# A change to a kernel

A Trainium2 kernel in raw Bass. Each change is traced through the code before it is run; then its result is given, and at the end why.

## The inputs

From the reference program:

~~~python
kernel_name = 'mk_sandwich_d1_jaxref_r2_48c96b'
~~~

The reference program's inputs, by name, type and shape:

~~~text
L0_attn_r: float32 [8, 2048, 512]
L0_attn_B_re: float32 [64]
L0_attn_B_im: float32 [64]
L0_attn_C_re: float32 [512, 64]
L0_attn_C_im: float32 [512, 64]
L0_attn_P_re: float32 [64]
L0_attn_P_im: float32 [64]
L0_attn_Q_re: float32 [64]
L0_attn_Q_im: float32 [64]
L0_attn_diag_re: float32 [64]
L0_attn_diag_im: float32 [64]
L0_attn_step: float32 [1]
L0_attn_D: float32 [1]
L0_ffn_wf: float32 [512, 512]
L0_ffn_uf: float32 [512, 512]
L0_ffn_bf: float32 [512]
L0_ffn_wi: float32 [512, 512]
L0_ffn_ui: float32 [512, 512]
L0_ffn_bi: float32 [512]
L0_ffn_wc: float32 [512, 512]
L0_ffn_uc: float32 [512, 512]
L0_ffn_bc: float32 [512]
L0_ffn_wo: float32 [512, 512]
L0_ffn_uo: float32 [512, 512]
L0_ffn_bo: float32 [512]
L0_ffn_in_c: float32 [512]
~~~

## The kernel

This version passes the check below. Parts that the changes do not touch are left out, as marked.

~~~python
import math
import numpy as np
import concourse.bass as bass
from concourse import mybir
from contextlib import ExitStack
F32 = mybir.dt.float32
F16 = mybir.dt.float16
I32 = mybir.dt.int32
ALU = mybir.AluOpType
ACT = mybir.ActivationFunctionType
AX = mybir.AxisListType
L, B, H, N = 2048, 8, 512, 64
NK = 16
G = 32
NG = H // G
EPS = 1e-5
WORDS = 53000
# ... lines 18 to 23 left out
SM_COS = SM_BO + 512
SM_SIN = SM_COS + 16
SM_ID = SM_SIN + 16
SM_DM = SM_ID + 128
SM_ONE = SM_DM + 64
# ... lines 29 to 34 left out
class Queue:
    def __init__(self):
        self.items = []
    def add(self, fn, wait=(), inc=None, by=1):
        self.items.append((fn, list(wait), inc, by))
        if inc is None:
            return None
        inc.n += by
        return (inc, inc.n)
    def hold(self, wait):
        self.items.append((None, list(wait), None, 0))
    def play(self, eng):
        seen = {}
        for fn, wait, inc, by in self.items:
            for t in wait:
# ... lines 50 to 52 left out
                if seen.get(s, 0) < v:
                    eng.wait_ge(s.handle, v)
# ... lines 55 to 58 left out
            if inc is not None:
                ins.then_inc(inc.handle, by)
def s4_lstm_program(nc, x, xr, xg, wts, cst, small, four, out):
    ctx = ExitStack()
    with ctx:
        big = ctx.enter_context(nc.sbuf_tensor("big", [128, WORDS], F32))
        bank = [ctx.enter_context(nc.psum_tensor(f"bank{i}", [128, 512], F32)) for i in range(8)]
        kpad = nc.dram_tensor("kpad", (H, 256), F32, kind="Internal")
        yd = nc.dram_tensor("yd", (NG, 128, NK, B, G), F32, kind="Internal").ap()
        wd = nc.dram_tensor("wd", (8, 128, 2, 4, 512), F16, kind="Internal").ap()
        pe, act, dve, pool, sp = (Queue() for _ in range(5))
        sems = []
        def sem(name):
            s = Sem(ctx.enter_context(nc.semaphore(name)))
            sems.append(s)
            return s
        top = [0]
        def take(n):
            a = top[0]
            top[0] += n
            assert top[0] <= WORDS, top[0]
            return big[:, a:a + n]
        def copy(e, o, i):
            return e.tensor_copy(o, i)
        def bc(ap, n):
            return ap.unsqueeze(2).to_broadcast([128, ap.shape[1], n])
        def bm(ap, n):
            return ap.unsqueeze(1).to_broadcast([128, n, ap.shape[1]])
        sm = take(SM_END)
        invS = take(4)
        ident = sm[:, SM_ID:SM_ID + 128]
        one = sm[:, SM_ONE:SM_ONE + 128]
        mhalf = sm[:, SM_MH:SM_MH + 1]
        s_sm = sem("s_sm")
        t_sm = sp.add(lambda e: e.dma_start(sm, small), inc=s_sm, by=16)
        keep = top[0]
        Cst = take(512)
        Ak = take(7 * 128).rearrange("p (k n) -> p k n", k=7)
        RT = take(128)
        Gm = take(128)
        mv = take(256).rearrange("p (t s) -> p t s", s=2)
        M, T, u, X, Y = [None] * 2, [None] * 2, [None] * 3, [None] * 2, [None] * 2
        def chans(n):
            return take(n * 256).rearrange("p (k h b) -> p k h b", k=n, h=G)
# ... lines 103 to 112 stand in the diff
        mx = take(8)
        scl = take(16).rearrange("p (r n) -> p r n", r=2)
        top[0] = conv0
        s_cst, s_four, s_kp = sem("s_cst"), sem("s_four"), sem("s_kp")
        s_dv, s_pl, s_ac, s_pe = sem("s_dv"), sem("s_pl"), sem("s_ac"), sem("s_pe")
        s_x = [sem(f"s_x{i}") for i in range(3)]
# ... lines 119 to 131 stand in the diff
        waste = take(512)
        xv = xr.rearrange("b k s h -> k s b h")
        t_x, t_stat = {}, {}
        def load_x(k):
# ... lines 136 to 143 stand in the diff
        def P(fn, *wait):
            return pool.add(fn, wait=[(s_pl, s_pl.n), *wait], inc=s_pl)
        def tt(o, a, b, op):
            return lambda e: e.tensor_tensor(o, a, b, op)
        def ts(o, a, s1, op0, s2=None, op1=None):
            if op1 is None:
                return lambda e: e.tensor_scalar(o, a, s1, None, op0)
            return lambda e: e.tensor_scalar(o, a, s1, s2, op0, op1)
        PB = sm[:, SM_PB:SM_PB + 520].rearrange("p (r n) -> p r n", r=8)
        Lr, Li, Br, Bi, Pr, Pi, Qr, Qi = (PB[:, r, :] for r in range(8))
        rr = [rowt[:, r, :] for r in range(24)]
        col = lambda r: r[:, 64:65]
        row = lambda r: r[:, 0:64]
        cosl = sm[:, SM_COS:SM_COS + 16]
        sinl = sm[:, SM_SIN:SM_SIN + 16]
        dmod = sm[:, SM_DM:SM_DM + 64]
        MUL, ADD, SUB = ALU.mult, ALU.add, ALU.subtract
# ... lines 161 to 169 left out
        HPr, HPi, HQr, HQi, LHr, LHi, QBr, QBi, QPr, QPi, Tr, Ti = rr[7:19]
# ... lines 171 to 179 left out
        def cmul(E_, orr, oi, ar, ai, br_, bi_, w1, w2):
            E_(tt(w1, ar, br_, MUL))
            E_(tt(w2, ai, bi_, MUL))
            E_(tt(orr, w1, w2, SUB))
            E_(tt(w1, ar, bi_, MUL))
            E_(tt(w2, ai, br_, MUL))
            return E_(tt(oi, w1, w2, ADD))
# ... lines 187 to 220 left out
        D(ts(w2, dmod, sg[7], MUL))
        D(tt(ei, w2, w1, SUB))
        E0 = EE[0][:, 0, :]
        D(lambda e: copy(e, E0[0:64, 0:64], er[0:64, :]))
        D(lambda e: e.tensor_scalar(E0[0:64, 64:128], ei[0:64, :], -1.0, None, MUL))
# ... lines 226 to 249 stand in the diff
            t = D(tt(dr, bc(cosl, 64), bm(nLr, 16), MUL))
            t = A(lambda e: e.activation(q1, dr, ACT.Square), t)
            D(tt(q2, bc(cosl, 64), bm(row(Li), 16), MUL))
            t2_ = D(tt(di, bc(s2, 64), q2, SUB))
            t = A(lambda e: e.activation(q3, di, ACT.Square), t2_)
            freq["sq"] = t
        def rec():
# ... lines 257 to 279 stand in the diff
            D(tt(n1, n1, n2, ADD))
            D(lambda e: e.reciprocal(n1, n1))
            D(tt(n2, k10r, k11r, MUL))
            D(tt(n3, k10i, k11i, MUL))
            D(tt(n2, n2, n3, ADD))
            D(tt(kr, n2, n1, MUL))
            D(tt(n2, k10i, k11r, MUL))
# ... lines 287 to 326 stand in the diff
        NB = 5
        t_aggr, t_mv = {}, {}
        def stats(k):
            i = k % 2
            for b in range(NB):
                t = dve.add(lambda e, b=b: e.bn_stats(st6[:, i, b, :], xt[k % 3][:, b, :]), wait=[t_x[k], t_aggr.get(k - 2)], inc=s_dv)
            for b in range(NB, 8):
                A(lambda e, b=b: e.activation(waste, xt[k % 3][:, b, :], ACT.Copy, accum_out=sums[:, i, 0, b - NB:b - NB + 1]), t_x[k])
            A(lambda e: e.activation(sums[:, i, 1, 0:8 - NB], sums[:, i, 0, 0:8 - NB], ACT.Copy, scale=-1.0 / H))
            A(lambda e: e.activation(mvk[:, k, NB:8, 0], sums[:, i, 0, 0:8 - NB], ACT.Copy, scale=1.0 / H))
            for b in range(NB, 8):
                ta = A(lambda e, b=b: e.activation(waste, xt[k % 3][:, b, :], ACT.Square, bias=sums[:, i, 1, b - NB:b - NB + 1],
                                                   accum_out=sums[:, i, 2, b - NB:b - NB + 1]))
            t_stat[k] = [t, ta]
            ta = A(lambda e: e.activation(mvk[:, k, NB:8, 1], sums[:, i, 2, 0:8 - NB], ACT.Copy, scale=1.0 / H))
            for b in range(NB):
# ... lines 343 to 377 stand in the diff
                VW(ts(invS[:, g:g + 1], scl[:, 0, g:g + 1], 2.0 ** -13, MUL))
                t_w[g, "s"] = VW(lambda e: e.reciprocal(scl[:, 1, g:g + 1], invS[:, g:g + 1]))
            def cut():
# ... lines 381 to 392 stand in the diff
        s_un, s_st, s_xe, s_mm, s_me, s_cv, s_gl, s_u0 = (sem(n) for n in ("s_un", "s_st", "s_xe", "s_mm", "s_me", "s_cv", "s_gl", "s_n0"))
        t_u, t_un, t_T, t_cv, t_gl, t_xe, t_me, t_y = {}, {}, {}, {}, {}, {}, {}, {}
# ... lines 395 to 401 stand in the diff
            src = bass.AP(kpad, g * G * 256, [[1, 128], [256, G], [1, 128]])
            t_T[g] = sp.add(lambda e: e.dma_start(T[g % 2], src), wait=[*w, freq["kp"]], inc=s_T[g % 2], by=16)
# ... lines 404 to 412 stand in the diff
        def state(g, k):
# ... lines 414 to 424 stand in the diff
        def outm(g, i):
            k, h0, h1 = pieces[i]
            n = n_mm[0]
            n_mm[0] += 1
            Mg = M[g % 2]
            w = 1 if k < 0 else 2 ** k
            lo = 0 if k < 0 else w
            o = bM[n % 2][:, 0:(h1 - h0) * w].rearrange("p (h t) -> p h t", t=w)
            if k < 0:
# ... lines 434 to 440 stand in the diff
        def conv(g, j):
# ... lines 442 to 448 stand in the diff
                t_cv.setdefault(g, []).append(t)
            if j % 2:
                h0 = 2 * j - 2
                w = [t] + ([t_y[g - 2]] if g >= 2 else [])
                oy = Y[g % 2].rearrange("p k b h -> p (k b) h")[:, :, h0:h0 + 4]
                t_cb[n_bank[0]] = t_gl[g] = act.add(
                    lambda e: e.activation(oy, bk[:, :].rearrange("p (h c) -> p c h", h=4), ACT.Gelu), wait=w, inc=s_gl)
                n_bank[0] += 1
# ... lines 457 to 516 stand in the diff
        inv = [invS[:, g:g + 1] for g in range(4)]
        bias = sm[:, SM_BIAS:SM_BIAS + 12].rearrange("p (g m) -> p g m", g=3)
        in_c = sm[:, SM_INC:SM_INC + 4]
        bo = sm[:, SM_BO:SM_BO + 512]
        bG = [(bank[0], bank[1]), (bank[2], bank[3])]
        bT, bH = bank[4:6], bank[6:8]
        s_xl = [sem(f"s_xl{i}") for i in range(R1)]
        s_yl = [sem(f"s_yl{i}") for i in range(2)]
        s_o = [sem(f"s_o{i}") for i in range(2)]
        (s_pr, s_tp, s_hi, s_lo, s_gm, s_ga, s_c, s_b0, s_hm, s_hd, s_th, s_hv, s_rs) = (
            sem(n) for n in ("s_pr", "s_tp", "s_hi", "s_lo", "s_gm", "s_ga", "s_c", "s_b0", "s_hm", "s_hd", "s_th", "s_hv", "s_rs"))
        t_xl, t_yl, t_x1, t_x2, t_tp, t_hi, t_lo, t_y2 = {}, {}, {}, {}, {}, {}, {}, {}
        t_h, t_hres = {}, {}
        n_t = [0]
        t_tb = {}
        def load_unit(q):
            j = q // 4
# ... lines 534 to 544 stand in the diff
            return pool.add(tt(v, v, mhalf, ALU.pow), wait=[t], inc=s_rs)
        t_r1, t_r2 = {}, {}
        def V1(fn, *w):
            return dve.add(fn, wait=[(s_pr, s_pr.n), *w], inc=s_pr)
        def prep_stat(q, c, bi, n):
            st, k = stt_[n % 4], 2 * q + c
            V1(lambda e: e.bn_stats(st[:, 0:6], yt[k % 2][:, :, bi, :]), t_yl[k], t_r2.get(n - 4))
            t_r1[n] = rsqrt(st[:, 7:8], V1(lambda e: e.bn_aggr(st[:, 6:8], st[:, 0:6])))
        def prep_add(q, c, bi, n):
            i, k, st, x2k = 2 * q + bi, 2 * q + c, stt_[n % 4], x2[n % 2]
# ... lines 555 to 560 left out
        def prep_norm(q, c, bi, n):
            i, st = 2 * q + bi, stt_[n % 4]
            t_x2[n] = V1(ts(x2[n % 2], x1[i % R1][:, c, :], st[:, 6:7], SUB, st[:, 7:8], MUL), t_r2[n])
        def prep_turn(q, c, bi, n):
            i = 2 * q + bi
            bk, x2k, dst = bT[n % 2], x2[n % 2], x2T[i % R]
            for kt in range(4):
                t = pe.add(lambda e, kt=kt: e.transpose(bk[:, kt * 128:(kt + 1) * 128], x2k[:, kt * 128:(kt + 1) * 128], ident),
                           wait=[t_x2[n], t_lo.get(n - 2)], inc=s_tp if kt == 3 else None)
# ... lines 570 to 572 left out
            th = act.add(lambda e: e.activation(hi, ps, ACT.Copy), wait=[t, t_h.get(i - R)], inc=s_hi)
            t_lo[n] = t_lo[i, c, "x"] = dve.add(tt(lo, ps, hi, SUB), wait=[th], inc=s_lo)
        parts = [(0, 0), (0, 1), (1, 0)]
        t_c, t_ga, t_cg = {}, {}, {}
        def xpart(i, m):
            src, b = x2T[i % R], i % 8
            bk = bG[m % 2]
            w = [t_lo[i, 0, "x"], t_lo[i, 1, "x"], *t_ga.get((i * 4 + m) - 2, [])]
            for g in range(3):
                o = bk[g // 2][:, (g % 2) * 256:(g % 2) * 256 + 256]
                for n, (kt, (lw, lx)) in enumerate((kt, p) for kt in range(4) for p in parts):
                    last = b == 0 and n == 11
                    t = pe.add(lambda e, g=g, o=o, kt=kt, lw=lw, lx=lx, n=n, last=last: e.matmul(
                        o, W[2 * g][:, lw, kt, m * 128:(m + 1) * 128], src[:, lx, kt, :],
                        start=(n == 0 and g != 1), stop=last, skip_group_check=True),
                        wait=[*w, t_W[2 * g]], inc=s_gm if last else None)
                if b == 0:
                    t_cg[i, m, g] = t
        def cpart(i, m):
            src = cb[(i - 1) % 2]
            bk = bG[m % 2]
            for g in range(3):
                o = bk[g // 2][:, (g % 2) * 256:(g % 2) * 256 + 256]
                for n, (kt, (lw, lx)) in enumerate((kt, p) for kt in range(4) for p in parts):
                    t = pe.add(lambda e, g=g, o=o, kt=kt, lw=lw, lx=lx, n=n: e.matmul(
                        o, W[2 * g + 1][:, lw, kt, m * 128:(m + 1) * 128], src[:, lx, kt, :],
                        start=False, stop=(n == 11), skip_group_check=True),
                        wait=[t_c[i - 1, kt], t_W[2 * g + 1]], inc=s_gm if n == 11 else None)
# ... lines 601 to 622 left out
        t_b0 = None
        def first_bias():
            D2 = lambda fn, *w: dve.add(fn, wait=[(s_b0, s_b0.n), *w], inc=s_b0)
            D2(lambda e: copy(e, inc16[:, 0, :], in_c))
            t = D2(tt(inc16[:, 1, :], in_c, inc16[:, 0, :], SUB))
            for g in range(3):
                for m in range(4):
                    o = bank[6][:, g * 4 + m:g * 4 + m + 1]
                    for n, (kt, (lw, lx)) in enumerate((kt, p) for kt in range(4) for p in parts):
                        tm = pe.add(lambda e, g=g, m=m, o=o, kt=kt, lw=lw, lx=lx, n=n: e.matmul(
                            o, W[2 * g + 1][:, lw, kt, m * 128:(m + 1) * 128], inc16[:, lx, kt:kt + 1], start=(n == 0), stop=(n == 11)),
                            wait=[t, t_W[2 * g + 1]], inc=s_hm if n == 11 else None)
            for g in range(3):
                t = D2(lambda e, g=g: e.scalar_tensor_tensor(bias0[:, g, :], bank[6][:, g * 4:g * 4 + 4], inv[g], bias[:, g, :], MUL, ADD), tm)
            return t
        n_h, n_o = [0], [0]
        t_hb, t_hp, t_ho = {}, {}, {}
        def last_state(j):
            src = cb[(8 * j + 7) % 2]
            for c in range(2):
                n = n_h[0]
                n_h[0] += 1
                bk = bH[n % 2]
                for a, (kt, (lw, lx)) in enumerate((kt, p) for kt in range(4) for p in parts):
                    t = pe.add(lambda e, bk=bk, c=c, a=a, kt=kt, lw=lw, lx=lx: e.matmul(
                        bk[:, :], src[:, lx, kt, c * 128:(c + 1) * 128], W[7][:, lw, kt, :], start=(a == 0), stop=(a == 11)),
                        wait=[t_c[8 * j + 7, kt], t_W[7], t_hb.get(n - 2), t_b0], inc=s_hm if a == 11 else None)
                t_hb[n] = dve.add(lambda e, bk=bk, c=c: e.scalar_tensor_tensor(cu[:, c, :], bk[:, :], inv[3], bo, MUL, ADD), wait=[t], inc=s_hd)
# ... lines 651 to 653 left out
        def head_mm(i, c):
# ... lines 655 to 658 left out
            bk, src, k = bH[n % 2], x2T[i % R], o % 3
            for a, (kt, (lw, lx)) in enumerate((kt, p) for kt in range(4) for p in parts):
                t = pe.add(lambda e, a=a, kt=kt, lw=lw, lx=lx: e.matmul(
                    bk[:, :], src[:, lx, kt, c * 128:(c + 1) * 128], W[6][:, lw, kt, :], start=(a == 0), stop=(a == 11)),
                    wait=[t_W[6], t_hb.get(n - 2)], inc=s_hm if a == 11 else None)
            t_h[i] = t
            t = t_hb[n] = dve.add(lambda e: e.scalar_tensor_tensor(hp[k], bk[:, :], inv[3], cu[:, c, :], MUL, ADD),
                                  wait=[t, (s_hd, s_hd.n), t_hp.get(o - 3)], inc=s_hd)
            t_hp[o, "t"] = act.add(lambda e: e.activation(hp[k], hp[k], ACT.Tanh), wait=[t], inc=s_th)
            return i, c, o
        def head_stat(i, c, n):
            st = sth[n % 3]
            V2(lambda e: e.bn_stats(st[:, 0:6], hp[n % 3]), t_hp[n, "t"])
            t_hp[n, "r"] = rsqrt(st[:, 7:8], V2(lambda e: e.bn_aggr(st[:, 6:8], st[:, 0:6])))
        def head_out(i, c, n):
            j, b, k, st = i // 8, i % 8, n % 2, sth[n % 3]
            t_hp[n] = V2(ts(ho[k], hp[n % 3], st[:, 6:7], SUB, st[:, 7:8], MUL), t_hp[n, "r"], t_ho.get(n - 2))
# ... lines 676 to 697 stand in the diff
                heads.append(head_mm(8 * j + n // 2, n % 2))
            if 1 <= n <= 16:
                head_stat(*heads[-1 if n == 16 else -2])
            if n >= 2:
                head_out(*heads.pop(0))
        for j in range(8):
            todo = []
            for b in range(8):
                i = 8 * j + b
                if b % 2 == 0 and i // 2 + 1 < NU:
                    q = i // 2 + 1
                    load_unit(q)
                    load_y(q, 0)
                    load_y(q, 1)
# ... lines 712 to 717 stand in the diff
                    if b:
                        cpart(i, m)
                    gates(i, m)
# ... lines 721 to 733 left out
        def _(e):
            sp.play(e)
        @block.scalar
        def _(e):
            act.play(e)
        @block.vector
        def _(e):
            dve.play(e)
        @block.gpsimd
        def _(e):
            pool.play(e)
        @block.tensor
        def _(e):
            pe.play(e)
_WN = ["wf", "uf", "wi", "ui", "wc", "uc", "wo", "uo"]
def kernel(**inputs):
# ... lines 750 to 756 left out
    wts = np.ascontiguousarray(np.stack([a[f"L0_ffn_{n}"].T.reshape(4, 128, 512).transpose(1, 0, 2).reshape(128, 2048) for n in _WN]))
    cst = np.ascontiguousarray(np.concatenate([a["L0_attn_C_re"].T, a["L0_attn_C_im"].T], 0))
# ... lines 759 to 786 left out
    for name, arr in (("x", x), ("xr", xr), ("xg", xg), ("wts", wts), ("cst", cst), ("small", small), ("four", four)):
        arrays[name] = arr
        args.append(nc.dram_tensor(name, arr.shape, _mybir.dt.from_np(arr.dtype), kind="ExternalInput").ap())
# ... lines 790 to 793 left out
~~~

## The check

Each version is built for the chip and then run in the instruction-level simulator with its race detector on. The run must end, and the outputs must be finite and agree with the reference within bounds. A version can fail by a data race, a semaphore race, a deadlock, NaN or inf, wrong values, a read of memory that it has not written, or a refusal by the build. The simulator fills memory that was never written with NaN and refuses most reads of bytes that still belong to an earlier tile.

## Change 1, to the kernel above

~~~diff
--- before.py
+++ after.py
@@ -103,10 +103,14 @@
         def cols():
             return take(4096).rearrange("p (h t) -> p h t", h=G)
         w_at = [top[0], top[0] + 4096]
-        M[0], T[0], u[0], X[0] = cols(), cols(), chans(16), chans(15)
+        M[0], T[0], u[0] = cols(), cols(), chans(16)
+        x0_at = top[0]
+        X[0] = chans(15)
+        w_at += [top[0], top[0] + 4096]
+        u[1] = chans(16)
         conv0 = top[0]
-        w_at += [top[0], top[0] + 4096]
-        u[1], u[2], X[1], M[1], T[1] = chans(16), chans(16), chans(15), cols(), cols()
+        u[2], X[1], M[1], T[1] = chans(16), chans(15), cols(), cols()
+        y0_at = top[0]
         Y = [take(4096).rearrange("p (k b h) -> p k b h", k=16, b=8) for _ in range(2)]
         win = take(2048)
         wout = take(2048).bitcast(F16).rearrange("p (l n) -> p l n", l=2)
@@ -119,13 +123,18 @@
         Fo = take(16 * 2 * 128).rearrange("p (k f s) -> p k f s", k=16, f=2)
         xt = [take(4096).rearrange("p (b h) -> p b h", b=8) for _ in range(3)]
         st6 = take(8 * 6 * 2).rearrange("p (i b s) -> p i b s", i=2, b=8)
-        big_t = [take(1024).rearrange("p (k n) -> p k n", k=16) for _ in range(6)]
-        Wri = take(2048).rearrange("p (k n) -> p k n", k=16)
-        Wmi = take(2048).rearrange("p (k n) -> p k n", k=16)
+        q1, q2, q3 = (take(1024).rearrange("p (k n) -> p k n", k=16) for _ in range(3))
+        EL = take(2048).rearrange("p (k n) -> p k n", k=16)
+        KL = take(2048).rearrange("p (k n) -> p k n", k=16)
+        ET = KL
         rowt = take(24 * 65).rearrange("p (r n) -> p r n", r=24)
         kap = take(16 * 16).rearrange("p (r n) -> p r n", r=16)
+        CF = take(4)
+        hc = take(6)
         Er2 = take(256).rearrange("p (a n) -> p a n", a=2)
         EE = [take(256).rearrange("p (a n) -> p a n", a=2) for _ in range(2)]
+        LT = take(512).rearrange("p (a n) -> p a n", a=4)
+        OE = take(512).rearrange("p (a f s) -> p a f s", a=2, f=2)
         V = take(128)
         Ksb = take(1024).rearrange("p (m s) -> p m s", m=4)
         sums = take(32).rearrange("p (i r c) -> p i r c", i=2, r=4)
@@ -136,8 +145,8 @@
             w = t_stat[k - 3] if k >= 3 else []
             t_x[k] = sp.add(lambda e: e.dma_start(xt[k % 3], xv[k]), wait=w, inc=s_x[k % 3], by=16)
         load_x(0)
+        t_cst = sp.add(lambda e: e.dma_start(Cst, cst), inc=s_cst, by=16)
         load_x(1)
-        t_cst = sp.add(lambda e: e.dma_start(Cst, cst), inc=s_cst, by=16)
         t_four = sp.add(lambda e: e.dma_start(Fo, four), inc=s_four, by=16)
         def D(fn, *wait):
             return dve.add(fn, wait=[(s_dv, s_dv.n), *wait], inc=s_dv)
@@ -226,24 +235,44 @@
         D(lambda e: copy(e, E0[64:128, 0:64], ei[64:128, :]))
         t_E = D(lambda e: copy(e, E0[64:128, 64:128], er[64:128, :]))
         t_neg = D(lambda e: e.tensor_scalar(Cst[64:128, :], Cst[64:128, :], -1.0, None, MUL), t_cst)
-        t_tr = pe.add(lambda e: e.transpose(bank[0][:, 0:128], E0, ident), wait=[t_E, t_sm], inc=s_pe)
-        t_ev = D(lambda e: copy(e, EE[0][:, 1, :], bank[0][:, 0:128]), t_tr)
+        t_tr = pe.add(lambda e: e.transpose(bank[4][:, 0:128], E0, ident), wait=[t_E, t_sm], inc=s_pe)
+        t_ev = D(lambda e: copy(e, EE[0][:, 1, :], bank[4][:, 0:128]), t_tr)
+        t_ak = {}
         def square(k):
-            cur, nxt, bk = EE[k % 2], EE[(k + 1) % 2], bank[k % 2]
+            cur, nxt, bk = EE[k % 2], EE[(k + 1) % 2], bank[4 + k % 2]
             pe.add(lambda e: e.matmul(bk[:, 0:128], cur[:, 1, :], cur[:, 0, :], start=True, stop=True),
                    wait=[(s_dv, s_dv.n)])
             t = pe.add(lambda e: e.matmul(bk[:, 128:256], cur[:, 0, :], cur[:, 1, :], start=True, stop=True), inc=s_pe)
-            D(tt(Ak[:, k, :], cur[:, 0, :], ident, ADD))
+            t_ak[k] = D(tt(Ak[:, k, :], cur[:, 0, :], ident, ADD))
             ps = bk[:, 0:256].rearrange("p (a n) -> p a n", a=2)
             D(lambda e: e.scalar_tensor_tensor(nxt, cur, 2.0, ps, MUL, ADD), t)
         squares = [lambda k=k: square(k) for k in range(7)]
-        squares.append(lambda: D(tt(RT, EE[1][:, 1, :], ident, ADD)))
-        dr, di, q1, q2, q3, q4 = big_t
+        squares.append(lambda: t_ak.update(R=D(tt(RT, EE[1][:, 1, :], ident, ADD))))
+        dr, di = EL[:, :, 0:64], EL[:, :, 64:128]
         s2 = kap[:, 1, :]
         nLr = rr[19][:, 0:64]
         freq = {}
         def A(fn, *wait):
             return act.add(fn, wait=[(s_ac, s_ac.n), *wait], inc=s_ac)
+        def factors():
+            cmul(D, QBr, QBi, Qr, Qi, Br, Bi, rr[20], rr[21])
+            cmul(D, QPr, QPi, Qr, Qi, Pr, Pi, rr[20], rr[21])
+            for o_, (wr, wi) in enumerate(((QBr, QBi), (QPr, QPi))):
+                D(lambda e, o_=o_, wr=wr: copy(e, CF[0:64, 2 * o_:2 * o_ + 1], col(wr)[0:64]))
+                D(lambda e, o_=o_, wi=wi: copy(e, CF[0:64, 2 * o_ + 1:2 * o_ + 2], col(wi)[0:64]))
+                D(lambda e, o_=o_, wi=wi: copy(e, CF[64:128, 2 * o_:2 * o_ + 1], col(wi)[64:128]))
+                D(lambda e, o_=o_, wr=wr: e.tensor_scalar(CF[64:128, 2 * o_ + 1:2 * o_ + 2], col(wr)[64:128], -1.0, None, MUL))
+            for o_, (wr, wi) in enumerate(((Br, Bi), (Pr, Pi))):
+                sgn = 1.0 - 2.0 * o_
+                a, b, c = (hc[:, 3 * o_ + r:3 * o_ + r + 1] for r in range(3))
+                D(lambda e, a=a, wr=wr, sgn=sgn: e.tensor_scalar(a[0:64], col(wr)[0:64], sgn, None, MUL))
+                D(lambda e, a=a, wi=wi, sgn=sgn: e.tensor_scalar(a[64:128], col(wi)[64:128], sgn, None, MUL))
+                D(lambda e, b=b, wi=wi, sgn=sgn: e.tensor_scalar(b[0:64], col(wi)[0:64], sgn, None, MUL))
+                D(lambda e, b=b, wr=wr, sgn=sgn: e.tensor_scalar(b[64:128], col(wr)[64:128], -sgn, None, MUL))
+                D(ts(c, b, -1.0, MUL))
+                for f, (p_, q_) in enumerate(((a, b), (c, a))):
+                    D(ts(LT[:, 2 * o_ + f, 0:64], dmod, p_, MUL))
+                    D(ts(LT[:, 2 * o_ + f, 64:128], dmod, q_, MUL))
         def denom():
             D(ts(nLr, row(Lr), -1.0, MUL))
             D(ts(s2, sinl, it2, MUL))
@@ -257,23 +286,31 @@
             D(tt(q1, q1, q3, ADD), freq["sq"])
             D(lambda e: e.reciprocal(q1, q1))
             D(tt(dr, dr, q1, MUL))
-            D(tt(di, di, q1, MUL))
-        def sums_of(o_):
-            (wr, wi), (ar, ai) = ((QBr, QBi), (Br, Bi)) if o_ == 0 else ((QPr, QPi), (Pr, Pi))
-            cmul(D, wr, wi, Qr, Qi, ar, ai, rr[20], rr[21])
-            D(tt(q1, dr, bm(row(wr), 16), MUL))
-            D(tt(q2, di, bm(row(wi), 16), MUL))
-            D(tt(q1, q1, q2, ADD))
-            D(tt(q3, dr, bm(row(wi), 16), MUL))
-            D(tt(q4, di, bm(row(wr), 16), MUL))
-            D(tt(q3, q3, q4, SUB))
-            kr, ki = kap[:, 2 + 2 * o_, :], kap[:, 3 + 2 * o_, :]
-            D(lambda e: e.tensor_reduce(kr, q1, AX.X, ADD))
-            D(lambda e: e.tensor_reduce(ki, q3, AX.X, ADD))
+            freq["E"] = D(tt(di, di, q1, MUL))
+        def turn_E():
+            freq["ET"] = []
+            for q in range(4):
+                bk = bank[6 + q % 2]
+                for c in range(4):
+                    t = pe.add(lambda e, q=q, c=c, bk=bk: e.transpose(bk[:, c * 128:(c + 1) * 128], EL[:, 4 * q + c, :], ident),
+                               wait=[freq["E"], *freq["ET"][q - 2:q - 1 if q >= 2 else 0]], inc=s_pe)
+                freq["ET"].append(A(lambda e, q=q, bk=bk: e.activation(
+                    ET[:, 4 * q:4 * q + 4, :], bk[:, :].rearrange("p (k n) -> p k n", k=4), ACT.Copy), t))
+        def inverse(o_, src, ticks):
+            bk = bank[6 + o_]
+            for k in range(16):
+                t = pe.add(lambda e, k=k: e.matmul(bk[:, 0:256], src[:, k, :], Fo[:, k].rearrange("p f s -> p (f s)"), start=(k == 0), stop=(k == 15)),
+                           wait=[*ticks, *freq["ET"], t_four], inc=s_pe if k == 15 else None)
+            freq["O", o_] = A(lambda e: e.activation(OE[:, o_].rearrange("p f s -> p (f s)"), bk[:, 0:256], ACT.Copy), t)
         def kappa():
+            for k in range(16):
+                t = pe.add(lambda e, k=k: e.matmul(bank[7][:, 4 * k:4 * k + 4], ET[:, k, :], CF, start=True, stop=True),
+                           wait=[*freq["ET"], (s_dv, s_dv.n)], inc=s_pe if k == 15 else None)
+            freq["sums"] = t
             k10r, k10i, k11r, k11i, n1, n2, n3, n4, n5, kr, ki = (kap[:, r, :] for r in range(2, 13))
-            for k_ in (k10r, k10i, k11r, k11i):
-                D(tt(k_, k_, cosl, MUL))
+            src = bank[7][:, 0:64].rearrange("p (k c) -> p c k", c=4)
+            for r, k_ in enumerate((k10r, k10i, k11r, k11i)):
+                freq["ksum"] = D(tt(k_, src[:, r, :], cosl, MUL), t)
             D(ts(k11r, k11r, 1.0, ADD))
             D(tt(n1, k11r, k11r, MUL))
             D(tt(n2, k11i, k11i, MUL))
@@ -287,40 +324,29 @@
             D(tt(n3, k10r, k11i, MUL))
             D(tt(n2, n2, n3, SUB))
             D(tt(ki, n2, n1, MUL))
-            D(tt(q1, bc(kr, 64), bm(row(Pr), 16), MUL))
-            D(tt(q2, bc(ki, 64), bm(row(Pi), 16), MUL))
-            D(tt(q1, q1, q2, SUB))
-            D(tt(q1, bm(row(Br), 16), q1, SUB))
-        def kappa2():
+        def kappa_E():
             kr, ki = kap[:, 11, :], kap[:, 12, :]
-            D(tt(q3, bc(ki, 64), bm(row(Pr), 16), MUL))
-            D(tt(q4, bc(kr, 64), bm(row(Pi), 16), MUL))
-            D(tt(q3, q3, q4, ADD))
-            D(tt(q3, bm(row(Bi), 16), q3, SUB))
-            D(tt(q2, q1, dr, MUL))
-            D(tt(q4, q3, di, MUL))
-            t = D(tt(Wri[:, :, 0:64], q2, q4, ADD))
-            A(lambda e: e.activation(Wmi[:, :, 64:128], Wri[:, :, 0:64], ACT.Copy), t)
-        def kappa3():
-            D(tt(q2, q3, dr, MUL))
-            D(tt(q4, q1, di, MUL))
-            t = D(tt(Wri[:, :, 64:128], q2, q4, SUB))
-            freq["W"] = [t, A(lambda e: e.activation(Wmi[:, :, 0:64], Wri[:, :, 64:128], ACT.Copy, scale=-1.0), t)]
-        def times():
-            for k in range(16):
-                pe.add(lambda e, k=k: e.matmul(bank[2][:, 0:128], Wri[:, k, :], Fo[:, k, 0, :], start=(k == 0), stop=False),
-                       wait=[*freq["W"], t_four])
-                t = pe.add(lambda e, k=k: e.matmul(bank[2][:, 0:128], Wmi[:, k, :], Fo[:, k, 1, :], start=False, stop=(k == 15)), inc=s_pe)
-            tv = D(lambda e: copy(e, V, bank[2][:, 0:128]), t)
-            for k in range(16):
-                pe.add(lambda e, k=k: e.matmul(bank[3][:, 0:128], Fo[:, k, 0, :], Wri[:, k, :], start=(k == 0), stop=False))
-                t = pe.add(lambda e, k=k: e.matmul(bank[3][:, 0:128], Fo[:, k, 1, :], Wmi[:, k, :], start=False, stop=(k == 15)), inc=s_pe)
-            D(lambda e: copy(e, Gm, bank[3][:, 0:128]), t)
+            D(tt(q1, bc(kr, 64), dr, MUL))
+            D(tt(q2, bc(ki, 64), di, MUL))
+            D(tt(KL[:, :, 0:64], q1, q2, ADD))
+            D(tt(q1, bc(kr, 64), di, MUL))
+            D(tt(q2, bc(ki, 64), dr, MUL))
+            freq["K"] = D(tt(KL[:, :, 64:128], q1, q2, SUB))
+        def vectors():
+            four_ = [(o_, f) for o_ in range(2) for f in range(2)]
+            for a, (o_, f) in enumerate(four_):
+                t = pe.add(lambda e, a=a, o_=o_, f=f: e.matmul(bank[4][:, 0:128], LT[:, 2 * o_ + f, :], OE[:, o_, f, :], start=(a == 0), stop=(a == 3)),
+                           wait=[(s_dv, s_dv.n), freq["O", 0], freq["O", 1]], inc=s_pe if a == 3 else None)
+            tv = A(lambda e: e.activation(V, bank[4][:, 0:128], ACT.Copy), t)
+            for a, (o_, f) in enumerate(four_):
+                t = pe.add(lambda e, a=a, o_=o_, f=f: e.matmul(bank[5][:, 0:128], OE[:, o_, f, :], LT[:, 2 * o_ + f, :], start=(a == 0), stop=(a == 3)),
+                           inc=s_pe if a == 3 else None)
+            freq["G"] = A(lambda e: e.activation(Gm, bank[5][:, 0:128], ACT.Copy), t)
             for m in range(4):
-                t = pe.add(lambda e, m=m: e.matmul(bank[4][:, m * 128:(m + 1) * 128], Cst[:, m * 128:(m + 1) * 128], V, start=True, stop=True),
-                           wait=[tv, t_neg], inc=s_pe)
+                t = pe.add(lambda e, m=m: e.matmul(bank[6][:, m * 128:(m + 1) * 128], Cst[:, m * 128:(m + 1) * 128], V, start=True, stop=True),
+                           wait=[tv, t_neg], inc=s_pe if m == 3 else None)
             D(lambda e: e.memset(Ksb, 0.0))
-            D(lambda e: copy(e, Ksb[:, :, 127:255], bank[4][:, :].rearrange("p (m s) -> p m s", m=4)), t)
+            D(lambda e: copy(e, Ksb[:, :, 127:255], bank[6][:, :].rearrange("p (m s) -> p m s", m=4)), t)
             t = D(ts(Ksb[:, :, 127:128], Ksb[:, :, 127:128], sm[:, SM_D:SM_D + 1], ADD))
             freq["kp"] = sp.add(lambda e: e.dma_start(kpad.ap().rearrange("(m p) s -> p m s", p=128), Ksb), wait=[t], inc=s_kp, by=16)
         mvk = mv.rearrange("p (k b) s -> p k b s", b=8)
@@ -343,35 +369,26 @@
                 t_aggr[k] = dve.add(lambda e, b=b: e.bn_aggr(mvk[:, k, b, :], st6[:, i, b, :]), wait=[t], inc=s_dv)
             P(ts(mvk[:, k, :, 1], mvk[:, k, :, 1], EPS, ADD), t_aggr[k], ta)
             t_mv[k] = P(tt(mvk[:, k, :, 1], mvk[:, k, :, 1], mhalf.to_broadcast([128, 8]), ALU.pow), t_sm)
-        load_x(2)
-        todo = [lambda: (denom(), squares[0]()), lambda: (rec(), squares[1]()), lambda: (sums_of(0), squares[2]()),
-                lambda: (sums_of(1), squares[3]()), lambda: (kappa(), squares[4]()), lambda: (kappa2(), squares[5]()),
-                lambda: (kappa3(), squares[6](), squares[7]()), lambda: times()]
-        for k in range(16):
-            stats(k)
-            if k + 3 < 16:
-                load_x(k + 3)
-            if 2 <= k < 2 + len(todo):
-                todo[k - 2]()
-        p1_end = [(q, q.n) for q in (s_dv, s_pl, s_ac, s_pe, s_kp, s_four, *s_x)]
         s_w, s_wd, s_wm, s_wp, s_wa, s_wl = (sem(n) for n in ("s_w", "s_wd", "s_wm", "s_wp", "s_wa", "s_wl"))
-        t_w, t_wst = {}, {}
+        t_w, t_wst, p1 = {}, {}, {}
         wbank = bank[7]
         def weight_tasks(n):
             g, i = n // 4, n % 4
             m = 2 * g + i % 2
             def load():
-                t_w[n] = sp.add(lambda e: e.dma_start(win, wts[m]), wait=[t_w[n - 1, "used"]] if n else p1_end, inc=s_w, by=16)
+                t_w[n] = sp.add(lambda e: e.dma_start(win, wts[m]), wait=[t_w[n - 1, "used"]] if n else p1["end"], inc=s_w, by=16)
             VW = lambda fn, *w: dve.add(fn, wait=[(s_wm, s_wm.n), *w], inc=s_wm)
             def most():
                 t_w[n, "used"] = VW(lambda e: e.tensor_reduce(mx[:, 2 + i:3 + i], win, AX.X, ALU.max, apply_absolute_value=True), t_w[n])
             def most2():
-                t = VW(tt(mx[:, 0:1], mx[:, 2:3], mx[:, 3:4], ALU.max))
-                t_w["p"] = pe.add(lambda e: e.transpose(wbank[0:1, 0:128], mx[:, 0:1], ident), wait=[t, t_sm], inc=s_wp)
+                t_w["m"] = VW(tt(mx[:, 0:1], mx[:, 2:3], mx[:, 3:4], ALU.max))
+            def turn():
+                t_w["p"] = pe.add(lambda e: e.transpose(wbank[0:1, 0:128], mx[:, 0:1], ident), wait=[t_w["m"], t_sm], inc=s_wp)
             def most3():
                 VW(lambda e: e.tensor_reduce(mx[0:1, 4:5], wbank[0:1, 0:128], AX.X, ALU.max), t_w["p"])
-                t = VW(ts(mx[0:1, 4:5], mx[0:1, 4:5], 1e-30, ALU.max))
-                t_w["p"] = pe.add(lambda e: e.matmul(wbank[:, 0:1], one[0:1, :], mx[0:1, 4:5], start=True, stop=True), wait=[t], inc=s_wp)
+                t_w["m"] = VW(ts(mx[0:1, 4:5], mx[0:1, 4:5], 1e-30, ALU.max))
+            def spread():
+                t_w["p"] = pe.add(lambda e: e.matmul(wbank[:, 0:1], one[0:1, :], mx[0:1, 4:5], start=True, stop=True), wait=[t_w["m"]], inc=s_wp)
             def most4():
                 VW(lambda e: copy(e, scl[:, 0, g:g + 1], wbank[:, 0:1]), t_w["p"])
                 VW(ts(scl[:, 0, g:g + 1].bitcast(I32), scl[:, 0, g:g + 1].bitcast(I32), 0x7F800000, ALU.bitwise_and))
@@ -381,12 +398,18 @@
                 t = act.add(lambda e: e.activation(win, win, ACT.Copy, scale=scl[:, 1, g:g + 1]), wait=[t_w[n], t_w[g, "s"]], inc=s_wa)
                 t_w["h"] = act.add(lambda e: e.activation(wout[:, 0, :], win, ACT.Copy), wait=[t, t_wst.get("last")], inc=s_wa)
             def cut2():
-                t = pool.add(tt(wout[:, 1, :], win, wout[:, 0, :], SUB), wait=[t_w["h"]], inc=s_wl)
+                t = dve.add(tt(wout[:, 1, :], win, wout[:, 0, :], SUB), wait=[t_w["h"]], inc=s_wl)
                 t_w[n, "used"] = t
                 t_wst[m] = t_wst["last"] = sp.add(lambda e: e.dma_start(wd[m].rearrange("p l k o -> p l (k o)"), wout), wait=[t, t_w["h"]], inc=s_wd, by=16)
             if i < 2:
-                return {1: load, 5: most} | ({8: most2, 10: most3, 12: most4} if i else {})
-            return {1: load, 6: cut, 10: cut2}
+                return [load, most] + ([most2, turn, most3, spread, most4] if i else [])
+            return [load, cut, cut2]
+        def weights_at(i):
+            if i == 1:
+                return dict(zip((-1, 4), weight_tasks(0))) | dict(zip((5, 10, 11, 12, 13, 14, 15), weight_tasks(1)))
+            if 2 <= i < 16:
+                return dict(zip((-1, 7, 8, 9, 10, 11, 12) if i % 4 < 2 else (-1, 6, 11), weight_tasks(i)))
+            return {}
         s_u = [sem(f"s_u{i}") for i in range(3)]
         s_T = [sem(f"s_T{i}") for i in range(2)]
         s_y = [sem(f"s_y{i}") for i in range(2)]
@@ -395,7 +418,7 @@
         bS, bM, bC = bank[0:2], bank[2:4], bank[4:7]
         NC = len(bC)
         def load_u(g):
-            w = [t_cv[g - 3][-1]] if g >= 3 else p1_end if g else []
+            w = [t_cv[g - 3][-1]] if g >= 3 else p1["end"] if g == 2 else []
             t_u[g] = sp.add(lambda e: e.dma_start(u[g % 3], xg[g].rearrange("s (k h b) -> s k h b", k=16, h=G)), wait=w, inc=s_u[g % 3], by=16)
         def load_T(g):
             w = [t_cv[g - 2][-1]] if g >= 2 else []
@@ -404,9 +427,8 @@
         def norm(g, q):
             ug = u[g % 3][:, 4 * q:4 * q + 4]
             st = lambda r: mvk[:, 4 * q:4 * q + 4, :, r].unsqueeze(2).to_broadcast([128, 4, G, 8])
-            eng = dve if g == 0 else pool
-            s_n = s_u0 if g == 0 else s_un
-            t = eng.add(lambda e: e.tensor_tensor(ug, ug, st(0), SUB), wait=[t_u[g], t_mv[15]], inc=s_n)
+            eng, s_n = (dve, s_u0) if g == 0 and q == 3 else (pool, s_un)
+            t = eng.add(lambda e: e.tensor_tensor(ug, ug, st(0), SUB), wait=[t_u[g], t_mv[4 * q + 3]], inc=s_n)
             t_un[g, q] = eng.add(lambda e: e.tensor_tensor(ug, ug, st(1), MUL), wait=[t], inc=s_n)
         n_st, n_mm, n_bank = [0], [0], [0]
         t_sb, t_mb, t_cb = {}, {}, {}
@@ -414,11 +436,11 @@
             n = n_st[0]
             n_st[0] += 1
             o = bS[n % 2][:, 0:256].rearrange("p (h b) -> p h b", h=G)
-            w = [t_un[g, k // 4], t_sb.get(n - 2)]
+            w = [t_un[g, k // 4], t_sb.get(n - 2), freq["G"]]
             ug, Xg = u[g % 3], X[g % 2]
             t = pe.add(lambda e: e.matmul(o, Gm, ug[:, k], start=True, stop=(k == 0)), wait=w, inc=s_st)
             if k:
-                t = pe.add(lambda e: e.matmul(o, RT, Xg[:, k - 1], start=False, stop=True), wait=[t_xe[g, k - 1]], inc=s_st)
+                t = pe.add(lambda e: e.matmul(o, RT, Xg[:, k - 1], start=False, stop=True), wait=[t_xe[g, k - 1], t_ak["R"]], inc=s_st)
             w = [t] + ([t_cv[g - 2][-1]] if g >= 2 else [])
             t_sb[n] = t_xe[g, k] = dve.add(lambda e: copy(e, Xg[:, k], o), wait=w, inc=s_xe)
         pieces = [(-1, 0, G)] + [(k, 0, G) for k in range(5)] + [(5, 0, 16), (5, 16, 32)] + [(6, 8 * i, 8 * i + 8) for i in range(4)]
@@ -434,7 +456,7 @@
                 a, r = Ak[:, 0, :], Cst[:, g * G:(g + 1) * G].unsqueeze(2)
             else:
                 a, r = Ak[:, k, :], Mg[:, h0:h1, 0:w]
-            need = [t_mb.get(n - 2)] + ([t_me[g, k - 1]] if k >= 0 else [])
+            need = [t_mb.get(n - 2), t_neg, t_ak[max(k, 0)]] + ([t_me[g, k - 1]] if k >= 0 else [])
             t = pe.add(lambda e: e.matmul(o, a, r, start=True, stop=True), wait=need, inc=s_mm)
             wt = [t] + ([t_cv[g - 2][-1]] if g >= 2 else [])
             t_mb[n] = t_me[g, k] = dve.add(lambda e: copy(e, Mg[:, h0:h1, lo:lo + w], o), wait=wt, inc=s_me)
@@ -442,7 +464,7 @@
             bk = bC[n_bank[0] % NC]
             for h in (2 * j, 2 * j + 1):
                 q = h % 4
-                w = [t_T[g], t_un[g, 3], t_xe[g, 14], t_me[g, 6]] + ([t_cb.get(n_bank[0] - NC)] if q == 0 else [])
+                w = [t_T[g], *(t_un[g, p] for p in range(4)), t_xe[g, 14], t_me[g, 6]] + ([t_cb.get(n_bank[0] - NC)] if q == 0 else [])
                 o = bk[:, q * 128:(q + 1) * 128].rearrange("p (k b) -> p k b", b=8)
                 pe.add(lambda e, h=h, o=o: e.matmul(o, T[g % 2][:, h, :], u[g % 3][:, :, h, :], start=True, stop=False), wait=w)
                 t = pe.add(lambda e, h=h, o=o: e.matmul(o[:, 1:16], M[g % 2][:, h, :], X[g % 2][:, :, h, :], start=False, stop=True), inc=s_cv)
@@ -457,60 +479,87 @@
             if j == 15:
                 t_y[g] = act.add(lambda e: e.dma_start(yd[g], Y[g % 2]), wait=[t_gl[g]], inc=s_y[g % 2], by=16)
         t_W = {}
+        W = [big[:, w_at[n // 2] + n % 2 * 2048:w_at[n // 2] + n % 2 * 2048 + 2048].bitcast(F16).rearrange("p (l k o) -> p l k o", l=2, k=4)
+             for n in (4, 0, 5, 1, 2, 3, 6, 7)]
+        s_W = [sem(f"s_W{n}") for n in range(8)]
+        def load_W(n, g):
+            t_W[n] = sp.add(lambda e: e.dma_start(W[n], wd[n]), wait=[t_cv[g][-1], t_wst[n]], inc=s_W[n], by=16)
+        load_x(2)
         load_u(0)
+        todo = [lambda: (denom(), squares[0]()), lambda: (rec(), turn_E(), squares[1]()), lambda: (kappa(), squares[2]()),
+                lambda: (inverse(0, EL, [freq["ksum"]]), squares[3]()), lambda: (kappa_E(), squares[4]()), lambda: (inverse(1, KL, [freq["K"]]), squares[5]()),
+                lambda: (vectors(), squares[6](), squares[7]())]
+        factors()
+        for k in range(16):
+            stats(k)
+            if k + 3 < 16:
+                load_x(k + 3)
+            if 1 <= k < 1 + len(todo):
+                todo[k - 1]()
+            if k % 4 == 3:
+                norm(0, k // 4)
+            if k >= 8:
+                for j in range(2 * (k - 8), 2 * (k - 8) + 2):
+                    if j < 12:
+                        state(0, j)
+                        outm(0, j)
+        load_u(1)
         load_T(0)
         for q in range(4):
-            norm(0, q)
-        for i in range(NG + 1):
-            if i == 1:
-                for q in (pe, act, dve, pool):
-                    q.hold(p1_end)
+            norm(1, q)
+        for j in range(12, 15):
+            state(0, j)
+        p1["end"] = [(q, q.n) for q in (s_dv, s_pl, s_ac, s_pe, s_kp, s_four, *s_x)]
+        for q in (pe, act, dve, pool):
+            q.hold(p1["end"])
+        for i in range(1, NG + 1):
+            tasks = weights_at(i)
+            if -1 in tasks:
+                tasks[-1]()
             if i < NG:
                 if i + 1 < NG:
                     load_u(i + 1)
                     for q in range(4):
                         norm(i + 1, q)
-                if i:
-                    load_T(i)
-            else:
-                W = [big[:, w_at[n // 2] + n % 2 * 2048:w_at[n // 2] + n % 2 * 2048 + 2048].bitcast(F16).rearrange("p (l k o) -> p l k o", l=2, k=4)
-                     for n in range(8)]
-                s_W = [sem(f"s_W{n}") for n in range(8)]
-                for n in (0, 2, 4, 1, 3, 5, 6, 7):
-                    t_W[n] = sp.add(lambda e, n=n: e.dma_start(W[n], wd[n]), wait=[t_cv[NG - 2][-1], t_wst["last"]], inc=s_W[n], by=16)
-            tasks = weight_tasks(i) if i < 16 else {}
+                load_T(i)
+            if i == NG - 1:
+                load_W(0, NG - 3)
+                load_W(2, NG - 3)
+            if i == NG:
+                for n in (4, 1):
+                    load_W(n, NG - 2)
             for j in range(16):
                 if i < NG:
                     if j < 15:
                         state(i, j)
                     if j < len(pieces):
                         outm(i, j)
-                if i:
-                    conv(i - 1, j)
+                conv(i - 1, j)
                 if j in tasks:
                     tasks[j]()
+        R, R1 = 11, 12
         now = [(s, s.n) for s in sems if s.n and s not in s_W]
-        for q in (pe, act, dve, pool, sp):
-            q.hold(now)
-        R, R1 = 11, 12
-        free = [(keep, w_at[0]), (w_at[1] + 4096, w_at[2]), (w_at[3] + 4096, WORDS)]
+        now_pe = [(s, v) for s, v in now if s not in (s_sm, s_cst, s_four, s_kp, s_w, s_wd, *s_x, *s_u, *s_T, *s_y)]
+        free = [(y0_at, y0_at + 4096), (x0_at, x0_at + 3840), (keep, w_at[0]), (w_at[1] + 4096, x0_at), (w_at[3] + 4096, y0_at), (y0_at + 4096, WORDS)]
         def take(n):
             for f, (a, b) in enumerate(free):
                 if b - a >= n:
                     free[f] = (a + n, b)
                     return big[:, a:a + n]
             raise AssertionError(free)
-        x2T = [take(1024).bitcast(F16).rearrange("p (l k t) -> p l k t", l=2, k=4) for _ in range(R)]
-        x1 = [take(1024).rearrange("p (c h) -> p c h", c=2) for _ in range(R1)]
+        yt = [take(1024).rearrange("p (g b h) -> p g b h", g=NG, b=2) for _ in range(2)]
+        x2T = [take(1024).bitcast(F16).rearrange("p (l k t) -> p l k t", l=2, k=4) for _ in range(2)]
+        x1 = [take(1024).rearrange("p (c h) -> p c h", c=2) for _ in range(2)]
+        x2 = [take(512) for _ in range(2)]
+        stt_ = [take(8) for _ in range(4)]
+        x2T += [take(1024).bitcast(F16).rearrange("p (l k t) -> p l k t", l=2, k=4) for _ in range(R - 2)]
+        x1 += [take(1024).rearrange("p (c h) -> p c h", c=2) for _ in range(R1 - 2)]
         cf = take(1024).rearrange("p (m t) -> p m t", m=4)
         cb = [take(1024).bitcast(F16).rearrange("p (l m t) -> p l m t", l=2, m=4) for _ in range(2)]
         gt = [take(768).rearrange("p (g t) -> p g t", g=3) for _ in range(2)]
-        yt = [take(1024).rearrange("p (g b h) -> p g b h", g=NG, b=2) for _ in range(2)]
-        x2 = [take(512) for _ in range(2)]
         cu = take(1024).rearrange("p (c o) -> p c o", c=2)
         hp = [take(512) for _ in range(3)]
         ho = [take(512) for _ in range(2)]
-        stt_ = [take(8) for _ in range(4)]
         sth = [take(8) for _ in range(3)]
         bias0 = take(12).rearrange("p (g m) -> p g m", g=3)
         inc16 = take(4).bitcast(F16).rearrange("p (l m) -> p l m", l=2)
@@ -534,11 +583,15 @@
             for i in (2 * q, 2 * q + 1):
                 b = i % 8
                 src = x[b, 256 * j:256 * j + 256, :].rearrange("(c s) h -> s c h", c=2)
-                t_xl[i] = sp.add(lambda e, i=i, src=src: e.dma_start(x1[i % R1], src), wait=[t_hres.get(i - R1)], inc=s_xl[i % R1], by=16)
+                t_xl[i] = sp.add(lambda e, i=i, src=src: e.dma_start(x1[i % R1], src), wait=[t_hres.get(i - R1), t_cv[NG - 2][-1]], inc=s_xl[i % R1], by=16)
         def load_y(q, c):
             j, b0 = q // 4, 2 * (q % 4)
             src = yd[:, :, 2 * j + c, b0:b0 + 2, :].rearrange("g t b h -> t g b h")
             n = 2 * q + c
+            if q == 0:
+                sp.add(lambda e: e.dma_start(yt[n][:, 0:NG - 1], src[:, 0:NG - 1]), wait=[t_y[NG - 3], t_y[NG - 2]], inc=s_yl[n], by=16)
+                t_yl[n] = V1(lambda e: copy(e, yt[n][:, NG - 1], Y[1][:, c, 0:2, :]), t_gl[NG - 1], (s_yl[n], s_yl[n].n))
+                return
             t_yl[n] = sp.add(lambda e: e.dma_start(yt[n % 2], src), wait=[t_y2.get(n - 2)], inc=s_yl[n % 2], by=16)
         def rsqrt(v, tick):
             t = pool.add(ts(v, v, EPS, ADD), wait=[tick], inc=s_rs)
@@ -676,22 +729,35 @@
             t = t_hres[i] = V2(tt(ho[k], ho[k], x1[i % R1][:, c, :], ADD), t_x1[i, c])
             dst = out[b, 256 * j + 128 * c:256 * j + 128 * c + 128, :]
             t_ho[n] = sp.add(lambda e: e.dma_start(dst, ho[k]), wait=[t], inc=s_o[k], by=16)
+        stages = (prep_stat, prep_add, prep_norm, prep_turn)
         def unit_tasks(q):
             turns = [[] for _ in range(8)]
-            stages = (prep_stat, prep_add, prep_norm, prep_turn)
             for at, (c, bi) in zip((0, 1, 3, 4), ((0, 0), (0, 1), (1, 0), (1, 1))):
                 n = n_t[0]
                 n_t[0] += 1
                 for d, f in enumerate(stages):
                     turns[at + d].insert(0, lambda f=f, c=c, bi=bi, n=n: f(q, c, bi, n))
             return [lambda tk=tk: [f() for f in tk] for tk in turns]
+        def first_unit(bi):
+            for f in stages:
+                for c in range(2):
+                    f(0, c, bi, n_t[0] + c)
+            n_t[0] += 2
         NU = 32
+        for q in (act, dve, pool):
+            q.hold([t_y[NG - 3], t_y[NG - 2], t_cv[NG - 2][-1]])
         load_unit(0)
         load_y(0, 0)
         load_y(0, 1)
-        for f in unit_tasks(0):
-            f()
-        t_b0 = first_bias()
+        load_W(3, NG - 2)
+        load_W(5, NG - 2)
+        pe.hold([t_gl[NG - 1]])
+        first_unit(0)
+        pe.hold(now_pe)
+        for q in (act, dve, pool, sp):
+            q.hold(now)
+        load_W(6, NG - 2)
+        load_W(7, NG - 2)
         heads = []
         def head(j, n):
             if n < 16:
@@ -712,6 +778,9 @@
                     todo = unit_tasks(q)
                 xpart(i, 0)
                 xpart(i, 1)
+                if i == 0:
+                    t_b0 = first_bias()
+                    first_unit(1)
                 for m in range(4):
                     if m >= 2:
                         xpart(i, m)
~~~

### Trace

1. The hunks, in order.
 - Layout: `u[1]` moves before `conv0`. `w_at[2:4]` now covers `u[1]` and the start of `u[2]`. `x0_at` and `y0_at` are new.
 - Phase-1 scratch: `q1..q3`, `EL`, `KL`/`ET`, `CF`, `hc`, `LT`, `OE`.
 - DMA order of `Cst`; squares move to banks 4 and 5; `t_ak` is added.
 - Frequency work: `factors`, `turn_E`, `inverse`, `kappa`, `kappa_E`, `vectors`, on banks 4 to 7.
 - Weight tasks are split and rescheduled; `cut2` goes to the vector queue.
 - `load_u`, `norm`, `state`, `outm` and `conv` get new waits. Group 0 overlaps phase 1.
 - `W` is remapped, and `load_W` is issued early.
 - Second phase: a new `free` order, `load_y(0, c)` reading `Y[1]`, `first_unit(0)` before the holds and `first_unit(1)` inside the unit loop.

2. Space. From `conv0` the phase-1 takes are 4096+12288+96+3072+2048+2048+1560+256+4+6+256+512+512+512+128+1024+32+512 = 28962 words. `conv0` is `keep`+1920+20224 = `keep`+22144, so the end is `keep`+51106. `keep` is `SM_END`+4. The named fields of `sm` sum to about 1400, and 53000 allows 1894. Some `SM_` lines are left out, but the visible fields leave room. In bytes, 51106 words are 204424 and `WORDS` is 212000. No fault appears.

3. Is the algebra of the new frequency path right? `kappa` multiplies `ET[:, k, :]`, transposed back by the matmul, with `CF`. Column 0 is (wr, wi), giving dr·wr+di·wi. Column 1 is (wi, −wr), giving dr·wi−di·wr. Both match the removed sums. `KL` holds kr·dr+ki·di and kr·di−ki·dr, the same (re, −im) form as `EL`. With `LT`, output row m<64 is Br·X0+Bi·Y0−Bi·X1+Br·Y1, and row 64+m is Bi·X0−Br·Y0+Br·X1+Bi·Y1. These equal the old `Wri`/`Wmi` products; `sgn` = −1 subtracts P. `Gm` is the transposed product. Values agree.

4. Are banks 6 and 7 safe? In `turn_E`, q=0 and q=1 slice an empty list; q=2 waits for ET[0] and q=3 for ET[1]. `kappa` waits for all of ET before writing bank 7. `inverse(0)` waits `freq["ksum"]` and ET; `inverse(1)` waits `freq["K"]`, a later tick on the same `s_dv` chain as the bank 7 reads. `KL` aliases `ET`; `kappa_E` follows `D(..., t)`, which waited for the last reader of `ET`. `vectors` waits `s_dv` and both `freq["O", ...]`. `square(6)` writes bank 4 after an `s_dv` value that includes the `Ksb` copy, which follows V's evacuation. This closes.

5. Does group 0 read unready data? At k=8 `state(0, 0)` needs `t_un[0, 0]`, queued at k=3; at k=12 `state(0, 8)` needs `t_un[0, 2]`, queued at k=11. `outm` waits `t_neg` and `t_ak`, all recorded by k=7, and `freq["G"]` is recorded by k=7 too. These use banks 0 to 3, while the shown frequency work uses 4 to 7. `X[0]`, `M[0]` and `u[1]` lie below `conv0`. The hold on `p1["end"]` precedes every overlay write by a compute queue; on sp, the win load and `load_u(2)` wait for it before `load_T(1)`. This closes.

6. Weights. At i=1 the task keys are −1,4 and 5,10..15; at i=2 they are −1,6,11; at i=4 they are −1,7; at i=5 they are −1,7..12. Each load after the first waits for the previous `"used"`, already recorded. `W[0]` and `W[2]` lie in `u[1]`, last read by conv 13; `load_W(0, NG - 3)` waits on it. `W[4]` and `W[1]` are in `T[0]` and `M[0]`, free after conv 14. `W[6]` and `W[7]` are in `u[2]`, whose last user is 14. `t_wst` stores are serial because `cut` waits for `t_wst["last"]`. This closes.

7. Early second phase. `yt` (2048) and two `x2T` fill `Y[0]`; two `x1`, `x2` and `stt_` take 3104 of `X[0]`'s 3840. Act, dve and pool hold `t_y[14]` and `t_cv[14][-1]`; sp waits in `load_unit` and `load_y`. The yd read covers groups 0 to 14, disjoint from the store of group 15. The 15th store is issued after its Gelu waited `t_y[13]`, so a partial count cannot satisfy `t_y[13]` falsely. The copy from `Y[1]` waits `t_gl[15]`. PE holds `t_gl[15]` before bank 4. This closes.

8. Where are unit 0's four pieces prepared? `first_unit(0)` handles bi=0 for c=0 and c=1. `first_unit(1)` handles bi=1, but it is called only in the loop, at i=0, after `xpart(i, 1)`. What precedes it at i=0? The branch `if b % 2 == 0 and i // 2 + 1 < NU` gives q=1 and runs `load_unit(1)`, `load_y(1, 0)`, `load_y(1, 1)` and `todo = unit_tasks(1)`.

9. Which buffer does `load_y(1, 0)` write? n = 2·1+0 = 2, so it writes `yt[0]` whole; `load_y(1, 1)` writes `yt[1]`. The only wait is `t_y2.get(n - 2)`, keys 0 and 1. At that moment of construction only bi=0 of unit 0 has been queued. `first_unit(1)` then queues `bn_stats(st[:, 0:6], yt[k % 2][:, :, bi, :])` with q=0, k=0 and 1, bi=1: reads of `yt[0]` and `yt[1]`. The setting of `t_y2` is in left-out lines, but no tick recorded there before `first_unit(1)` can cover a later-queued instruction; an absent key means no wait at all.

10. Could something else hold sp back? `sp.hold(now)` uses counts taken before any second-phase work. `load_W(6)` and `load_W(7)` wait on conv 14 and stores. `load_unit(1)` waits on absent `t_hres` entries and conv 14. None depends on bi=1. On the reader's side, the wait `t_yl[0]` is the tick of unit 0's copy, already passed. On dve the bi=1 `bn_stats` sits behind `first_bias`, which waits for matmuls on PE, so the DMA may well land first. The accesses are unordered; the Trainium skill's introduction to independent engines calls unsynchronised access to the same memory a real hazard.

11. A second oddity: `unit_tasks(1)` takes n=2..5 first, so `first_unit(1)` uses n=6,7 and its `n-2`, `n-4` lookups find nothing. Bank 4 is protected for n=6, since `xpart(0)` already made PE wait for `t_lo[0, ...]`. `x2[0]` is protected because the vector queue's `lo` waited for the evacuation after the transposes. These do not add a certain fault.

12. Ranking: the unordered rewrite of `yt[0]` and `yt[1]` by unit 1's loads against unit 0's bi=1 reads stands on every schedule. Wrong values would follow, but the race detector meets it first. Nothing traced earlier deadlocks or is refused. The forecast is a data race.

Verdict before the run: it fails with a data race (chance of passing: 5 in 100).

### Result

The version failed with a data race.

~~~text
RaceCondition: Single-core race (core 0)
READ(big) without proper synchronization with prior op WRITE(big) that updates s_yl0 to 32, but this READ only waited on s_yl0 >= 16. The prior op is SDMA packets on HWDGE queue of SP (qSPDynamicHW) engines 0,1,2,3,4,5,6,7,8,9,10,11,12,13,14,15 (#90 on engine 0).
Prior Instruction I-244 :  SP DMACopy wait:S[s_pr]>=7 out=[dt.float32@big_set+39679:[[53000, 128], [64, 16], [1, 64]]] in=[dt.float32@yd_set+64:[[4096, 128], [524288, 16], [1, 64]]] queue=qSPDynamicHW mode=Copy oob_is_err=True cce_op=AluOpType.bypass single_packet=False ant_dge_precooked=True  update:S[s_yl0]+=16
Current Instruction I-5080 : DVE BNStats wait:S[s_pr]>=16 out=[dt.float32@big_set+18703:[[53000, 128], [1, 6]]] in=[dt.float32@big_set+39711:[[53000, 128], [64, 16], [1, 32]]]  update:S[s_pr]++1
~~~

## Trying a fix

Steps 8 and 9 found this. The write raising `s_yl0` to 32 is `load_y(1, 0)`; the BNStats at +39711 reads the bi=1 half of `yt[0]`, at +39679. The prior DMA's `s_pr` >= 7 covers only bi=0. Queueing unit 1 after `first_unit(1)` supplies the wait and mends step 11's numbering.

~~~diff
--- before.py
+++ after.py
@@ -771,4 +771,9 @@
             for b in range(8):
                 i = 8 * j + b
+                xpart(i, 0)
+                xpart(i, 1)
+                if i == 0:
+                    t_b0 = first_bias()
+                    first_unit(1)
                 if b % 2 == 0 and i // 2 + 1 < NU:
                     q = i // 2 + 1
@@ -777,9 +782,4 @@
                     load_y(q, 1)
                     todo = unit_tasks(q)
-                xpart(i, 0)
-                xpart(i, 1)
-                if i == 0:
-                    t_b0 = first_bias()
-                    first_unit(1)
                 for m in range(4):
                     if m >= 2:
~~~

With `first_unit(1)` queued first, `t_y2` for keys 0 and 1 should name the bi=1 ticks, so unit 1's loads wait for every read of unit 0. The pieces of unit 0 take n=2 and 3, and unit 1 takes 4 to 7, so the slot lookups run in order again. No space or tick count changes. The setting of `t_y2` is left out, and a second fault in the early overlap may have been hidden; both risks look moderate. Chance of passing: 78 in 100.

The patched version passed the check.

The run confirms that the race is gone and that the outputs are right; the patched version was not run on a chip. The patch moves calls during construction and leaves the order of instructions within each queue as it was: what changes is the ticks and slot numbers that they look up. It cures the fault: the early preparation stays, and unit 1's `yt` loads lose only an unsafe head start over unit 0's bi=1 reads. In the forecast, "The pieces of unit 0 take n=2 and 3" holds for bi=1 only; bi=0 has 0 and 1. What `t_y2` records rests on left-out lines.

## Why change 1 failed

The code decides the case: a reload issued on `sp` must be ordered after every compute read of what it overwrites, by its own wait or by an earlier one in its queue, and a tick looked up during construction can name only readers already queued. Here no other wait made up for the early lookup. Before the change, `for f in unit_tasks(0):` queued all four pieces of unit 0 ahead of the loop that loads unit 1. A chip could be harmed too, under the rule on shared memory that step 10 cites; the damage itself was not run.

The trace in hindsight. Steps 8 to 10 decided it.

Step 1's "the start of `u[2]`" is false: `W[6]` and `W[7]` take 2 × 2048 = 4096 words, all of `u[2]`. Step 2's byte comparison, "51106 words are 204424", omits `keep`. Offset 39679 equals `keep`+38272, so `keep` is 1407, the end is 52513 words, and that is 210052 of 212000 bytes; it still fits.

Step 9 left open whether the `t_y2` key was absent; the printed `s_pr` >= 7 shows that a tick existed but came too early. Two `V1` copies and four statistics steps give 6, so 7 is likely the first `prep_add`, whose body is left out. Step 11's n=6 agrees with offset 18703, which is `stt_[2]`; n=2 would give the same slot, so it is the order of the calls that fixes n=6. The patched version lacks that oddity, because `first_unit(1)` takes n=2 and 3 first.

To carry over. When a prefetch into a double buffer looks up its release tick while the program is being built, check that every reader of the old contents is queued before that lookup or is ordered before the load in some other way, especially where a change splits one unit's work around the prefetch.
